# A change to a kernel

A Trainium2 kernel in raw Bass. Each change is traced through the code before it is run; then its result is given, and at the end why.

## The inputs

From the reference program:

~~~python
kernel_name = 'mk_macaron_d1_jaxref_r8_c2b3c5'
~~~

The reference program's inputs, by name, type and shape:

~~~text
L0_attn_x: float32 [16, 256, 128]
L0_attn_Wq: float32 [128, 128]
L0_attn_bq: float32 [128]
L0_attn_Wk: float32 [128, 128]
L0_attn_bk: float32 [128]
L0_attn_Wv: float32 [128, 128]
L0_attn_bv: float32 [128]
L0_attn_Wo: float32 [128, 128]
L0_attn_bo: float32 [128]
L0_ffn_w1_w: float32 [512, 128]
L0_ffn_w1_s: float32 [512]
L0_ffn_w2_w: float32 [512, 128]
L0_ffn_w2_s: float32 [512]
L0_ffn_h1_w: float32 [512, 512]
L0_ffn_h1_s: float32 [512]
L0_ffn_h2_w: float32 [512, 512]
L0_ffn_h2_s: float32 [512]
L0_ffn_w3_w: float32 [128, 512]
L0_ffn_w3_s: float32 [128]
~~~

## The kernel

This version passes the check below. Parts that the changes do not touch are left out, as marked.

~~~python
from contextlib import ExitStack
import concourse.bass as bass
from concourse import mybir
F32 = mybir.dt.float32
F32R = mybir.dt.float32r
I32 = mybir.dt.int32
ALU = mybir.AluOpType
ACT = mybir.ActivationFunctionType
AX = mybir.AxisListType
P = 128
BANKS = 8
TOK = 512
TT = TOK // P
HT = 4
SLOTS = 4
# ... lines 16 to 21 left out
SEQ = 256
# ... lines 23 to 27 left out
UNITS = 16
# ... lines 29 to 38 left out
CREDIT = 2
# ... lines 40 to 43 left out
def macaron_kernel(nc, x, w_ffn, w_att, s12, sg, s3, bqk, bv, bo, eye, sel, low_rows, out):
    NT = x.shape[0] // P
    NB = NT // TT
    NP = NB // 2
    NBATCH = x.shape[0] // SEQ
    NPAIR = NBATCH // 2
# ... lines 50 to 53 left out
    with ctx:
# ... lines 55 to 58 left out
        bank = [ctx.enter_context(nc.psum_tensor(f"bank{i}", [P, 512], F32)) for i in range(BANKS)]
# ... lines 60 to 67 left out
        BQK = sb("BQK", [P, 2])
# ... lines 69 to 96 left out
        silu = sb("silu", [P, SLOTS, TOK], F32, ffn)
        full = sb("full", [P, SLOTS, TOK], F32, ffn)
# ... lines 99 to 120 left out
        qk_full = sb("qk_full", [P, 2, 2 * SEQ], F32, att)
# ... lines 122 to 147 left out
        xlo_done = sem("xlo_done")
# ... lines 149 to 153 left out
        h_lo = sem("h_lo")
        hid_mm = sem("hid_mm")
        g_hi = sem("g_hi")
        g_lo = sem("g_lo")
        out_mm = sem("out_mm")
        y_scaled = sem("y_scaled")
        y_back = sem("y_back")
        x_added = sem("x_added")
# ... lines 162 to 175 left out
        q_full = sem("q_full")
        k_full = sem("k_full")
# ... lines 178 to 184 left out
        max_twice = sem("max_twice")
# ... lines 186 to 199 left out
        att_added = sem("att_added")
# ... lines 201 to 205 left out
        XN1 = NB + NPAIR
        L1_TILES = HT * 2
        HID_TILES = HT * 4
# ... lines 209 to 223 left out
        def in_step(u, prev, own=True):
            at = [(0, u - SKEW)] if own else []
            if prev:
                at.append((1, u - SKEW + UNITS))
            return [(d, v) for d, v in at if 0 <= v < UNITS + 4]
        def used_last(banks, prev, u):
            before = prev + banks[:u]
            return next((d for d in range(1, len(before) + 1) if before[-d] == banks[u]), u + 1)
# ... lines 232 to 240 left out
        def _(sp):
# ... lines 242 to 256 left out
            for dst, src in ((BQK[:, :], bqk), (BO[:, :], bo.partition_broadcast(P)), (WA[:, :, :], w_att),
# ... lines 258 to 275 left out
            sp.wait_ge(h_lo, NB * HT)
# ... lines 277 to 282 left out
            def next_pair(i, par):
                write_qk(i + 2, par)
                for bb in range(2):
                    sp.wait_ge(b_mm, 2 * UNITS * i + UNITS * (bb + 1))
# ... lines 287 to 292 left out
            with sp.Fori(0, NP) as i:
                sp.wait_ge(x_added, NB + 2 * i + 2 + CREDIT)
# ... lines 295 to 297 left out
        def _(pool):
# ... lines 299 to 324 left out
            def norms(first, last, width):
                with pool.Fori(first, last) as n:
# ... lines 327 to 340 left out
            pool.wait_ge(out_mm, NB)
            clear_v(1)
            def add_bias(b):
                pool.wait_ge(att_added, b + 1)
                xs = X[:, bass.ds(2 * b, 2), :]
                pool.tensor_tensor(xs, xs, BO[:, :].unsqueeze(1).broadcast_to([P, 2, P]), op=ALU.add)\
                    .then_inc(bias_added, 1)
            def max_again(b, bb):
                for qt in range(2):
                    pool.wait_ge(max_done, UNITS * b + 8 * qt + 8)
                    by_lane = neg_max[:, bb, qt, :].rearrange("p (i r) -> p i r", i=LANES)
                    top = by_lane[:, :, 0:DEEP]
                    pool.tensor_tensor(by_lane[:, :, HEADS:HEADS + DEEP], top, by_lane[:, :, DEEP:2 * DEEP], op=ALU.add)\
                        .then_inc(max_twice, 1)
            def low_part(q, w):
                pool.wait_ge((q_hi, k_hi)[w], q + 1)
                pool.tensor_tensor(qk[:, 2 * w + 1, :], qk_full[:, w, :], qk[:, 2 * w, :].bitcast(F32),
                                   op=ALU.subtract).then_inc((q_lo, k_lo)[w], 1)
            def low_parts(q):
                low_part(q, 0)
                low_part(q, 1)
            def norm_for(i):
# ... lines 363 to 368 stand in the diff
            low_parts(2)
            pool.wait_ge(bias_set, 1)
            with pool.Fori(1, NPAIR - 2) as i:
                max_again(2 * i, 0)
                add_bias(2 * i - 2)
                norm_for(i)
                max_again(2 * i + 1, 1)
                add_bias(2 * i - 1)
                low_parts(i + 2)
            max_again(NBATCH - 4, 0)
            add_bias(NBATCH - 6)
            max_again(NBATCH - 3, 1)
            add_bias(NBATCH - 5)
            max_again(NBATCH - 2, 0)
            add_bias(NBATCH - 4)
            max_again(NBATCH - 1, 1)
            rsqrt_steps(NORMS1, K * NORMS1)
            with pool.Fori(NBATCH - 3, NBATCH) as b:
                add_bias(b)
            norms(NORMS1 + 1, NORMS1 + NP, 8)
        @block.scalar
        def _(act):
            A = nc.scalar
            A.sem_inc(g_hi, CREDIT)
            A.sem_inc(exp_done, CREDIT)
            def weight_hi(k):
                act.wait_ge(w_in[k], 16)
                A.activation(part_of(WH, k), raw_of(k), ACT.Copy).then_inc(w_hi, 1)
            def split_x(n, j, of=None):
                act.wait_ge(xT_done, n + 1)
                A.activation(x_hi[:, j, :], bank[of or 6 + j][:, :], ACT.Copy).then_inc(xhi_done, 1)
            def product_hi(n0, t):
                act.wait_ge(h_full, n0 + t + 1)
                A.activation(act_hi[0][:, t // HT, t % HT, :], silu[:, t % SLOTS, :], ACT.Copy).then_inc(h_hi, 1)
            def layer1(n0, between={}):
                for t in range(L1_TILES):
                    act.wait_ge(gate_mm, n0 + t + 1)
                    wait(act, h_lo, n0 + t - SLOTS + 1)
                    A.activation(silu[:, t % SLOTS, :], bank[GATE_BANKS[t]][:, :], ACT.Silu,
                                 scale=S12[:, 0, t % HT:t % HT + 1]).then_inc(silu_done, 1)
                    if t >= 1:
                        product_hi(n0, t - 1)
                    if t in between:
                        between[t]()
            def hidden(n0, layer, j, between={}):
                for t in range(HT):
                    n = n0 + t
                    act.wait_ge(hid_mm, n + 1)
                    act.wait_ge(g_lo, n + 1)
                    A.activation(full[:, t, :], bank[4 + t % 2][:, :], ACT.Gelu,
                                 scale=SG[:, layer, t:t + 1])
                    A.activation(act_hi[1 + layer][:, j, t, :], bank[4 + t % 2][:, :], ACT.Gelu,
                                 scale=SG[:, layer, t:t + 1]).then_inc(g_hi, 1)
                    if t in between:
                        between[t]()
# ... lines 424 to 436 stand in the diff
                act.wait_ge(v_mm, q + 1)
                A.activation(v_cols(par)[:, :, 0:HD], bank[of][:, :].rearrange("p (n c) -> p n c", c=HD), ACT.Copy)\
                    .then_inc(v_set, 1)
            def x_to_sbuf(q, of=6):
                act.wait_ge(a_xT, q + 1)
                A.activation(xT[:, :], bank[of][:, :], ACT.Copy).then_inc(a_xT_sb, 1)
            def high_q(q, of=7):
                act.wait_ge(q_mm, q + 1)
                wait(act, qk_written, WRITES * q)
                A.activation(qk[:, 0, :], bank[of][:, :], ACT.Identity, bias=BQK[:, 0:1]).then_inc(q_hi, 1)
            def high_k(q, of=6):
                act.wait_ge(k_mm, q + 1)
                A.activation(qk[:, 2, :], bank[of][:, :], ACT.Identity, bias=BQK[:, 1:2]).then_inc(k_hi, 1)
            def ffn_phase(f):
                t1, t2, nb = f * NB * HT, f * NP * HID_TILES, f * NB
                def body(i, first=False, more=True):
# ... lines 453 to 459 stand in the diff
                        act.wait_ge(att_in, 16 * N_ATT_CONSTS)
                        A.activation(SEL[:, :, :], xT[:, :].rearrange("p (j k) -> p j k", j=DEEP), ACT.Copy)\
                            .then_inc(sel_set, 1)
# ... lines 463 to 474 stand in the diff
                    hidden(g + 3 * HT, 1, 1)
                    if more:
                        layer1(t1 + L1_TILES * (i + 1))
                    else:
                        output(nb + 2 * i, 0)
                        if into_att:
# ... lines 481 to 488 stand in the diff
                    split_x(nb, 0)
                    weight_hi(2)
                    split_x(nb + 1, 1)
                    weight_hi(3)
                    act.wait_ge(consts_in, 16 * N_CONSTS)
# ... lines 494 to 500 stand in the diff
                body(NP - 1, more=False)
            ffn_phase(0)
            def exp_unit(b, bb, v):
                act.wait_ge(b_mm, UNITS * b + v + 1)
                act.wait_ge(pv_mm, GROUPS * b + v // 4 - 2 + 1 + CREDIT)
                A.activation(probs[:, v % 8, :], bank[B_BANKS[bb][v]][:, :], ACT.Exp, scale=SCALE)\
                    .then_inc(exp_done, 1)
            def evacuate_o(b):
                act.wait_ge(pv_mm, GROUPS * b + GROUPS + CREDIT)
                A.activation(oT[:, :, :], bank[4][:, :], ACT.Copy).then_inc(o_out, 1)
            def top_max(b):
                act.wait_ge(m_T, b + 1)
                A.activation(m_top[:, :], bank[6][:, 0:SEQ], ACT.Copy, scale=LOW_ROWS[:, 0:1]).then_inc(m_hi, 1)
            def o_to_sbuf(b):
                act.wait_ge(on_T, b + 1)
                A.activation(onT[:, :], bank[6][:, 0:SEQ], ACT.Copy).then_inc(on_T_sb, 1)
            def attend(b, bb, prev=True, prev2=True, own=True, steps=UNITS, ahead=None, v_pair=None):
                for u in range(steps):
# ... lines 519 to 525 stand in the diff
                    if u == 3 and prev2:
                        o_to_sbuf(b - 2)
                    if u == 9 and v_pair is not None:
                        set_v(*v_pair)
                    if u == 7 and ahead is not None:
                        x_to_sbuf(ahead)
                    if u in (9, 11) and ahead is not None:
# ... lines 533 to 542 stand in the diff
            att_body(0, 0, first=True)
            att_body(1, 1)
            with act.Fori(1, NPAIR // 2 - 1) as n:
                att_body(2 * n, 0)
                att_body(2 * n + 1, 1)
            att_body(NPAIR - 2, 0, ahead=False)
            att_body(NPAIR - 1, 1, ahead=False, more=False)
            attend(NBATCH, 0, own=False, steps=SKEW + 4)
            ffn_phase(1)
        @block.vector
        def _(dve):
            D = nc.vector
            D.sem_inc(g_lo, SLOTS)
            D.sem_inc(x_added, CREDIT)
            def weight_lo(k):
                dve.wait_ge(w_hi, k + 1)
                D.tensor_tensor(part_of(WL, k), raw_of(k), part_of(WH, k).bitcast(F32), op=ALU.subtract)\
                    .then_inc(w_lo, 1)
            def weight_lo_max(k):
                if k < 2:
                    dve.wait_ge(w_lo, k + 1)
                else:
                    dve.wait_ge(w_lo_rest, k - 1)
# ... lines 566 to 608 left out
            def low_x(n, j, of=None):
                dve.wait_ge(xhi_done, n + 1)
                D.tensor_tensor(x_lo[:, j, :], bank[of or 6 + j][:, :], x_hi[:, j, :].bitcast(F32), op=ALU.subtract)\
                    .then_inc(xlo_done, 1)
            def product_lo(n0, t):
                dve.wait_ge(h_hi, n0 + t + 1)
                D.tensor_tensor(act_lo[0][:, t // HT, t % HT, :], silu[:, t % SLOTS, :],
                                act_hi[0][:, t // HT, t % HT, :].bitcast(F32), op=ALU.subtract)\
                    .then_inc(h_lo, 1)
            def layer1(n0, between={}):
                for t in range(L1_TILES):
                    dve.wait_ge(silu_done, n0 + t + 1)
                    dve.wait_ge(up_mm, n0 + t + 1)
                    D.scalar_tensor_tensor(out=silu[:, t % SLOTS, :], in0=bank[UP_BANKS[t]][:, :],
                                           scalar=S12[:, 1, t % HT:t % HT + 1], in1=silu[:, t % SLOTS, :],
                                           op0=ALU.mult, op1=ALU.mult).then_inc(h_full, 1)
                    if t >= 1:
                        product_lo(n0, t - 1)
                    if t in between:
                        between[t]()
            def hidden(n0, layer, j, between=()):
                for t in range(HT):
                    dve.wait_ge(g_hi, n0 + t + 1 + CREDIT)
                    D.tensor_tensor(act_lo[1 + layer][:, j, t, :], full[:, t, :],
                                    act_hi[1 + layer][:, j, t, :].bitcast(F32), op=ALU.subtract)\
                        .then_inc(g_lo, 1)
                    for step in between[t:t + 1]:
                        step()
            def residual(n, tile0, j):
                dve.wait_ge(y_back, n + 1)
                xs = X[:, bass.ds(tile0, TT), :]
                D.tensor_tensor(xs, bank[6 + j][:, :].rearrange("p (t d) -> p t d", t=TT), xs, op=ALU.add)\
                    .then_inc(x_added, 1)
            def low_qk(q, c, of=None):
                hi, lo, b = ((q_hi, q_lo, 7), (k_hi, k_lo, 6))[c // 2]
                b = of or b
                dve.wait_ge(hi, q + 1)
                D.scalar_tensor_tensor(out=qk[:, c + 1, :], in0=bank[b][:, :],
                                       scalar=BQK[:, c // 2:c // 2 + 1], in1=qk[:, c, :].bitcast(F32),
                                       op0=ALU.add, op1=ALU.subtract).then_inc(lo, 1)
            def set_bias():
                dve.wait_ge(bv_out, 1)
                D.tensor_tensor(BO[:, :], bank[3][:, 0:P], BO[:, :], op=ALU.add).then_inc(bias_set, 1)
            def max_unit(b, bb, u, banks=None):
                dve.wait_ge(a_mm, UNITS * b + u + 1)
# ... lines 654 to 676 left out
                                    o_sum[:, qt, :, 0:3].unsqueeze(3).broadcast_to([P, 4, 3, HD]), op=ALU.mult)
                D.tensor_tensor(o_rows(3, 4)[:, :, :, 0, :], o_of(1)[:, :, :, 0:HD],
                                o_sum[:, :, :, 3].unsqueeze(3).broadcast_to([P, 2, 4, HD]), op=ALU.mult)\
                    .then_inc(o_norm, 1)
            def add_att(b, tile0):
                dve.wait_ge(y_mm, b + 1)
                xs = X[:, bass.ds(tile0, 2), :]
                D.tensor_tensor(xs, bank[6][:, 0:SEQ].rearrange("p (t d) -> p t d", t=2), xs, op=ALU.add)\
                    .then_inc(att_added, 1)
            def ffn_phase(f):
                t1, t2, nb, n0 = f * NB * HT, f * NP * HID_TILES, f * NB, f * NORMS1
                def body(i, first=False, more=True, before_last=False):
                    g = t2 + HID_TILES * i
                    into_att = f == 0 and not more
                    n, tile0 = n0 + i + 1, 8 * i + 8
                    steps = norm_steps(n, tile0) if more else []
                    for step in steps[0:1]:
                        step()
                    def first_step():
                        product_lo(t1 + L1_TILES * i, L1_TILES - 1)
                        for step in steps[1:2]:
                            step()
# ... lines 699 to 707 stand in the diff
                    if more:
                        normalise(n, tile0, 0)
                        normalise(n, tile0 + 4, 4)
                    att_steps = norm_steps(NP, 0) if before_last else []
# ... lines 712 to 718 stand in the diff
                    if before_last:
# ... lines 720 to 742 stand in the diff
                        step()
                    weight_lo(0)
                    weight_lo(1)
                    normalise(n0, 0, 0)
                    normalise(n0, 4, 4)
                    low_x(nb, 0)
                    weight_lo_max(0)
                    weight_lo_max(1)
                    low_x(nb + 1, 1)
                    dve.wait_ge(consts_in, 16 * N_CONSTS)
                    D.tensor_scalar(S3H[:, :], S3[:, :], 0.5, None, ALU.mult).then_inc(s3_half, 1)
                    side = {t: lambda k=t + 2: weight_lo_max(k) for t in range(5)}
                    layer1(t1, side | {5: all_lo_max, 6: take_flag})
                    dve.wait_ge(max_cleared, 1)
                    dve.wait_ge(x_rest_in, 16 * (NP - 1))
                    dve.wait_ge(att_in, 16 * N_ATT_CONSTS)
                else:
                    b = NBATCH - 1
                    layer1(t1, {0: lambda: norm_o(b), 1: lambda: scale_o(b), 5: lambda: add_att(b, 2 * b)})
                    dve.wait_ge(bias_added, NBATCH)
                body(0, first=True)
                with dve.Fori(1, NP - 2 if f == 0 else NP - 1) as i:
# ... lines 765 to 767 left out
                body(NP - 1, more=False)
            ffn_phase(0)
            def attend(b, bb, prev=True, prev2=True, more=True, steps=(), steps_at=7, norm=None, norm_at=3):
                for u in range(UNITS):
                    if more:
# ... lines 773 to 782 left out
                    if u >= steps_at:
                        for step in steps[u - steps_at:u - steps_at + 1]:
                            step()
                    if u == TOKENS + 1 and prev:
                        norm_o(b - 1)
                    if u == TOKENS + 2 and prev:
                        scale_o(b - 1)
            def att_body(i, par, ahead=True, more=True, first=False):
                if ahead:
                    q = i + 2
                    steps, norm = norm_steps(norm_of(q), 4 * q, 4), (norm_of(q), 4 * q, 4)
                else:
                    steps, norm = (), None
                attend(2 * i, 0, prev=not first, prev2=not first, steps=steps)
                if more:
                    attend(2 * i + 1, 1, prev2=not first, norm=norm)
                else:
                    attend(2 * i + 1, 1, more=False, steps=norm_steps(NORMS1, 0, biased=4), steps_at=2,
                           norm=(NORMS1, 0, 8), norm_at=10)
            att_body(0, 0, first=True)
            att_body(1, 1)
            with dve.Fori(1, NPAIR // 2 - 1) as n:
                att_body(2 * n, 0)
# ... lines 806 to 814 stand in the diff
            T = nc.tensor
            T.sem_inc(pv_mm, CREDIT)
            MM = T.matmul
            def split_mm(dst, w, xs, general):
                todo = [(wh, part) for (wh, _), (xh, xl) in zip(w, xs) for part in (xh, xl)]
                if general:
                    todo += [(wl, part) for (_, wl), (xh, xl) in zip(w, xs) for part in (xh, xl)]
                for k, (a, b) in enumerate(todo):
                    ins = MM(dst, a, b, start=k == 0, stop=k == len(todo) - 1)
                return ins
            def w_of(c, t):
                return WH[:, c, P * t:P * t + P], WL[:, c, P * t:P * t + P]
            def layer1(n0, nblk, general, between={}):
                for t in range(L1_TILES):
                    j, n = t // HT, n0 + t
                    if t % HT == 0:
                        pe.wait_ge(xlo_done, nblk + j + 1)
                    xs = [(x_hi[:, j, :], x_lo[:, j, :])]
                    last = n - 3 if t >= 3 else n - 2
                    if t != 2:
                        wait(pe, silu_done, last + 1)
                    split_mm(bank[GATE_BANKS[t]][:, :], [w_of(C_W1, t % HT)], xs, general).then_inc(gate_mm, 1)
                    if t != 2:
                        wait(pe, h_full, last + 1)
                    split_mm(bank[UP_BANKS[t]][:, :], [w_of(C_W2, t % HT)], xs, general).then_inc(up_mm, 1)
                    if t in between:
                        between[t]()
            def inputs_of(layer, j):
                return [(act_hi[layer][:, j, k, :], act_lo[layer][:, j, k, :]) for k in range(HT)]
            def hidden(n0, layer, j, ready_sem, ready, general, between={}):
                pe.wait_ge(ready_sem, ready)
                xs = inputs_of(layer, j)
                c0 = (C_H1, C_H2)[layer]
                for t in range(HT):
                    pe.wait_ge(g_hi, n0 + t + 1)
                    split_mm(bank[4 + t % 2][:, :], [w_of(c0 + k, t) for k in range(HT)], xs, general)\
                        .then_inc(hid_mm, 1)
                    if t in between:
                        between[t]()
            def output(nblk, j, g_ready, general):
                pe.wait_ge(g_lo, g_ready + SLOTS)
                split_mm(bank[6 + j][:, :], [w_of(C_W3, k) for k in range(HT)], inputs_of(2, j), general)\
                    .then_inc(out_mm, 1)
            def transpose_x(nx, j, to=None):
                pe.wait_ge(xn_done, nx + 1)
                for t in range(TT):
                    ins = T.transpose(bank[to or 6 + j][:, P * t:P * t + P], xn[:, 4 * j + t, :], EYE[:, :])
                ins.then_inc(xT_done, 1)
            def transpose_y(nblk, j):
                pe.wait_ge(y_scaled, nblk + 1)
                for t in range(TT):
                    ins = T.transpose(bank[6 + j][:, P * t:P * t + P], yT[:, j, P * t:P * t + P], EYE[:, :])
                ins.then_inc(y_back, 1)
            def transpose_att(q, t0, to=6):
                pe.wait_ge(xn_done, NB + q + 1)
# ... lines 870 to 872 left out
            def project_q(q, to=7):
                pe.wait_ge(a_xT_sb, q + 1)
                MM(bank[to][:, :], WA[:, 0, :], xT[:, :], start=True, stop=True).then_inc(q_mm, 1)
            def project_k(q, to=6):
                pe.wait_ge(a_xT_sb, q + 1)
                MM(bank[to][:, :], WA[:, 1, :], xT[:, :], start=True, stop=True).then_inc(k_mm, 1)
# ... lines 879 to 883 left out
            def max_scores(b, par, bb, u, banks, prev):
                qt, jj, lane = a_unit(u)
                rows = slice(32 * lane, 32 * lane + 32)
                wait(pe, max_done, UNITS * b + u - used_last(banks, prev, u) + 1)
# ... lines 888 to 892 left out
            def scores(b, par, bb, v):
                jj, kt, lane = b_unit(v)
                rows = slice(32 * lane, 32 * lane + 32)
                wait(pe, exp_done, UNITS * b + v - used_last(B_BANKS[bb], B_BANKS[1 - bb], v) + 1 + CREDIT)
# ... lines 897 to 902 left out
            def weigh(b, par, bb, g, kt):
                pe.wait_ge(exp_done, UNITS * b + 4 * g + 2 * kt + 2 + CREDIT)
# ... lines 905 to 933 left out
                pe.wait_ge(on_T_sb, b + 1)
                for qt in range(2):
                    dst = bank[6][:, P * qt:P * qt + P]
                    ins = MM(dst, onT[:, P * qt:P * qt + P], WA[:, 3, :], start=True, stop=True)
                ins.then_inc(y_mm, 1)
            def ffn_bodies(f, general):
                t1, t2, nb, nx = f * NB * HT, f * NP * HID_TILES, f * NB, f * XN1
                def body(i, first=False, more=True):
                    g = t2 + HID_TILES * i
                    hl = t1 + L1_TILES * i
                    into_att = f == 0 and not more
                    def tokens():
                        pe.wait_ge(h_full, hl + L1_TILES)
                        pe.wait_ge(bv_spread, 1)
                        MM(bank[3][:, 0:P], BVB[:, :], WA[:, 3, :], start=True, stop=True).then_inc(bv_out, 1)
                        transpose_att(0, 0, 0)
                    def entry(*us):
                        for u in us:
                            if u == 0:
                                pe.wait_ge(qk_loaded[0], LOADS)
                            if u == 1:
                                pe.wait_ge(v_set, 1)
# ... lines 956 to 985 stand in the diff
                            pe.wait_ge(g_hi, g + 4 * HT + CREDIT)
                        def output_b():
                            pe.wait_ge(xlo_done, nb + 2 * i + 4)
                            output(nb + 2 * i + 1, 1, g + 4 * HT, general)
                        layer1(hl + L1_TILES, nb + 2 * i + 2, general, {1: output_a, 4: output_b})
                    else:
                        pe.wait_ge(x_added, nb + 2 * i + CREDIT)
                        output(nb + 2 * i, 0, g + 3 * HT, general)
# ... lines 994 to 1016 stand in the diff
                with pe.Fori(1, NP - 1) as i:
                    body(i)
                body(NP - 1, more=False)
            def ffn_phase(f, low_weights):
                if f == 0:
                    pe.wait_ge(eye_in, 16)
                    transpose_x(0, 0)
                    transpose_x(1, 1)
                    pe.wait_ge(w_lo, 2)
                    def sum_low_max():
                        pe.wait_ge(ones_set, 1)
                        pe.wait_ge(lo_reduced, len(W_GROUPS) + 1)
                        MM(bank[6][0:1, 0:1], ONES[:, 0:1], lo_max[:, len(W_GROUPS):len(W_GROUPS) + 1],
                           start=True, stop=True).then_inc(flag_sum, 1)
                    layer1(0, 0, True)
                    sum_low_max()
                    pe.wait_ge(flag_set, 1)
                    pe.reg_load(low_weights, flag[0:1, 0:1].bitcast(I32))
                with pe.If_ne(low_weights, 0):
                    ffn_bodies(f, True)
                with pe.Else():
                    ffn_bodies(f, False)
            low_weights = T.alloc_register("low_weights")
            ffn_phase(0, low_weights)
            def attend(b, pair, par, bb, prev=True, prev2=True, own=True, more=True, steps=UNITS,
                       ahead=None, v_pair=None):
                npar, nbb = (par, 1) if bb == 0 else (1 - par, 0)
                ppar, pbb = (par, 0) if bb == 1 else (1 - par, 1)
                if more:
                    of = pair + 1 - nbb
                    pe.wait_ge(qk_loaded[2 * npar + nbb], LOADS // 2 * (of - npar) + LOADS)
                def rows_of_max():
                    if prev2:
                        pe.wait_ge(o_norm, b - 1)
                    elif prev:
# ... lines 1052 to 1057 stand in the diff
                        at = (b - d, par, bb) if d == 0 else (b - d, ppar, pbb)
                        if d == 0 and v == 0:
                            pe.wait_ge(m_lo, b + 1)
                        if v < UNITS:
                            scores(*at, v)
                        if d == in_step(u, prev, own)[-1][0] and u == 1 and own:
                            rows_of_max()
                        if v >= 7 and v % 4 == 3:
                            weigh(*at, v // 4 - 1, 0)
                            weigh(*at, v // 4 - 1, 1)
                    if u == 1 and own and not prev:
                        rows_of_max()
                    if u == 3 and prev2:
                        if own:
                            pe.wait_ge(m_lo, b + 1)
                        else:
                            pe.wait_ge(o_norm, b - 1)
# ... lines 1075 to 1083 stand in the diff
                            pe.wait_ge(att_added, b - 1)
                        pe.wait_ge(m_lo, b + 1)
                        project_v(v_pair, 6)
                    if u == 7 and ahead is not None:
                        if prev2:
                            pe.wait_ge(att_added, b - 1)
                        pe.wait_ge(m_lo, b + 1)
                        pe.wait_ge(v_set, pair + 2)
                        transpose_att(ahead, 0, 6)
# ... lines 1093 to 1103 stand in the diff
                            pe.wait_ge(att_added, b - 1)
                        tokens_of_o(b - 1)
            def att_body(i, par, ahead=True, more=True, first=False):
                attend(2 * i, i, par, 0, prev=not first, prev2=not first, v_pair=i + 1 if more else None)
                attend(2 * i + 1, i, par, 1, prev2=not first, more=more, ahead=i + 2 if ahead else None)
            att_body(0, 0, first=True)
            att_body(1, 1)
            with pe.Fori(1, NPAIR // 2 - 1) as n:
                att_body(2 * n, 0)
                att_body(2 * n + 1, 1)
            att_body(NPAIR - 2, 0, ahead=False)
            att_body(NPAIR - 1, 1, ahead=False, more=False)
            attend(NBATCH, NPAIR, 0, 0, own=False, more=False, steps=SKEW + 4)
            ffn_phase(1, low_weights)
def kernel(**inputs):
    import numpy as np
    import concourse.bacc as bacc
    from concourse.bass_utils import run_bass_kernel_spmd
    g = {k.removeprefix("L0_"): np.asarray(v) for k, v in inputs.items()}
    x = g["attn_x"]
    def columns(v):
        return v.reshape(-1, P).T
# ... lines 1126 to 1158 left out
~~~

## The check

Each version is built for the chip and then run in the instruction-level simulator with its race detector on. The run must end, and the outputs must be finite and agree with the reference within bounds. A version can fail by a data race, a semaphore race, a deadlock, NaN or inf, wrong values, a read of memory that it has not written, or a refusal by the build. The simulator fills memory that was never written with NaN and refuses most reads of bytes that still belong to an earlier tile. The race detector takes semaphore waits and drains, with what follows from them, as order. Queue order serves between TensorE's matmuls and transposes, except in the row-tile case below; on another engine it does not order a compute instruction's write after an earlier compute instruction's read, whatever the distance. It also counts as data races, when nothing orders them, two engines on one PSUM bank and 32-partition quadrant, reads included; two matmuls from different row tiles of one tiling mode into one bank and quadrant; and two Pool instructions in which different Q7 cores both read or both write the same 16 partitions, the cores being counted from each operand's start partition. A wait on an engine's compute instruction covers its earlier compute instructions. Most reads of SBUF or PSUM bytes last written under another tensor's name are refused, padding included.

## Change 1, to the kernel above

~~~diff
--- before.py
+++ after.py
@@ -363,6 +363,7 @@
                 n = norm_of(i + 2)
                 rsqrt_steps(n, K * n, 4)
             pool.wait_ge(att_in, 16 * N_ATT_CONSTS)
+            low_parts(1)
             max_again(0, 0)
             norm_for(0)
             max_again(1, 1)
@@ -424,13 +425,13 @@
             def output(n, j):
                 act.wait_ge(out_mm, n + 1)
                 A.activation(yT[:, j, :], bank[6 + j][:, :], ACT.Copy, scale=S3H[:, 0:1]).then_inc(y_scaled, 1)
-            def full_part(q, w):
+            def full_part(q, w, of=6):
                 act.wait_ge((q_mm, k_mm)[w], q + 1)
                 act.wait_ge(qk_written, WRITES * q)
-                A.activation(qk_full[:, w, :], bank[6][:, :], ACT.Identity, bias=BQK[:, w:w + 1])\
+                A.activation(qk_full[:, w, :], bank[of][:, :], ACT.Identity, bias=BQK[:, w:w + 1])\
                     .then_inc((q_full, k_full)[w], 1)
             def high_part(q, w):
-                act.wait_ge((q_full, k_full)[w], q - 1)
+                act.wait_ge((q_full, k_full)[w], q)
                 A.activation(qk[:, 2 * w, :], qk_full[:, w, :], ACT.Copy).then_inc((q_hi, k_hi)[w], 1)
             def set_v(q, par, of=6):
                 act.wait_ge(v_ready, par + 1)
@@ -453,7 +454,9 @@
                     g = t2 + HID_TILES * i
                     into_att = f == 0 and not more
                     before = nb + 2 * i - 2
-                    side = {0: lambda: product_hi(t1 + L1_TILES * i, L1_TILES - 1)}
+                    def last_product():
+                        product_hi(t1 + L1_TILES * i, L1_TILES - 1)
+                    side = {0: last_product}
                     if not first:
                         side |= {1: lambda: output(before, 0), 2: lambda: output(before + 1, 1)}
                     if into_att:
@@ -463,12 +466,17 @@
                         A.activation(BVB[:, :], EYE[:, :], ACT.Identity, scale=0.0, bias=BV[:, 0:1])\
                             .then_inc(bv_spread, 1)
                         def first_x_to_sbuf():
+                            last_product()
                             act.wait_ge(sel_set, 1)
                             x_to_sbuf(0, 0)
-                        side[3] = first_x_to_sbuf
+                        def first_k():
+                            high_k(0, 2)
+                            output(before, 0)
+                        side = {0: first_x_to_sbuf, 1: lambda: high_q(0, 1), 2: first_k,
+                                3: lambda: output(before + 1, 1)}
                     hidden(g, 0, 0, side)
-                    hidden(g + HT, 0, 1, {1: lambda: high_q(0, 1), 2: lambda: high_k(0, 2)} if into_att else {})
-                    hidden(g + 2 * HT, 1, 0, {0: lambda: set_v(0, 0, 3)} if into_att else {})
+                    hidden(g + HT, 0, 1, {3: lambda: set_v(0, 0, 3)} if into_att else {})
+                    hidden(g + 2 * HT, 1, 0)
                     if more:
                         split_x(nb + 2 * i + 2, 0)
                         split_x(nb + 2 * i + 3, 1)
@@ -481,8 +489,10 @@
                             x_to_sbuf(1, 4)
                         output(nb + 2 * i + 1, 1)
                         if into_att:
-                            high_q(1, 5)
-                            high_k(1, 4)
+                            full_part(1, 0, 5)
+                            high_part(1, 0)
+                            full_part(1, 1, 4)
+                            high_part(1, 1)
                 if f == 0:
                     weight_hi(0)
                     weight_hi(1)
@@ -494,7 +504,7 @@
                     layer1(t1, {t: lambda k=t + 4: weight_hi(k) for t in range(3)})
                     act.wait_ge(s3_half, 1)
                 else:
-                    layer1(t1, {3: lambda: o_to_sbuf(NBATCH - 1)})
+                    layer1(t1, {0: lambda: evacuate_o(NBATCH - 1), 3: lambda: o_to_sbuf(NBATCH - 1)})
                 body(0, first=True)
                 with act.Fori(1, NP - 1) as i:
                     body(i)
@@ -519,7 +529,7 @@
                     for d, v in in_step(u, prev, own):
                         if v < UNITS:
                             exp_unit(b - d, (bb + d) % 2, v)
-                        if v == UNITS + 3:
+                        if v == UNITS + 3 and own:
                             evacuate_o(b - d)
                     if u == 1 and own:
                         top_max(b)
@@ -533,10 +543,9 @@
                         full_part(ahead, (u - 9) // 2)
                     if u in (10, 12) and ahead is not None:
                         high_part(ahead, (u - 10) // 2)
-                    if u == steps - 1 and not own:
+                    if u in (1, 2) and not own:
                         act.wait_ge(qk_written, WRITES * NPAIR)
-                        split_x(NB, 0)
-                        split_x(NB + 1, 1, 5)
+                        split_x(NB + u - 1, u - 1, (1, 5)[u - 1])
             def att_body(i, par, ahead=True, more=True, first=False):
                 attend(2 * i, 0, prev=not first, prev2=not first, v_pair=(i + 1, 1 - par) if more else None)
                 attend(2 * i + 1, 1, prev2=not first, ahead=i + 2 if ahead else None)
@@ -699,9 +708,9 @@
                     def entry_max(*us):
                         for u in us:
                             max_unit(0, 0, u, ENTRY_BANKS)
-                    hidden(g, 0, 0, [first_step] + ([lambda: None, set_bias] if into_att else steps[2:]))
-                    hidden(g + HT, 0, 1, [lambda: None, lambda: low_qk(0, 0, 1), lambda: low_qk(0, 2, 2)]
-                           if into_att else ())
+                    hidden(g, 0, 0, [first_step] + ([set_bias, lambda: low_qk(0, 0, 1), lambda: low_qk(0, 2, 2)]
+                                                    if into_att else steps[2:]))
+                    hidden(g + HT, 0, 1)
                     if not first:
                         residual(nb + 2 * i - 2, 8 * i - 8, 0)
                         residual(nb + 2 * i - 1, 8 * i - 4, 1)
@@ -712,7 +721,8 @@
                     for step in att_steps[0:1]:
                         step()
                     hidden(g + 2 * HT, 1, 0, att_steps[1:] if before_last else
-                           ())
+                           [lambda: None, lambda: entry_max(0), lambda: entry_max(1, 2), lambda: entry_max(3)]
+                           if into_att else ())
                     if more:
                         low_x(nb + 2 * i + 2, 0)
                         low_x(nb + 2 * i + 3, 1)
@@ -720,23 +730,17 @@
                         hidden(g + 3 * HT, 1, 1, [lambda: None, lambda: None, lambda: normalise(NP, 0, 0),
                                                   lambda: normalise(NP, 4, 4)])
                     elif into_att:
-                        hidden(g + 3 * HT, 1, 1, [lambda: entry_max(0, 1), lambda: entry_max(2),
-                                                  lambda: entry_max(3, 4), lambda: entry_max(5)])
+                        hidden(g + 3 * HT, 1, 1, [lambda: entry_max(4, 5), lambda: entry_max(6),
+                                                  lambda: entry_max(7, 8), lambda: entry_max(9)])
                     else:
                         hidden(g + 3 * HT, 1, 1)
                     if more:
                         layer1(t1 + L1_TILES * (i + 1))
                     else:
                         if into_att:
-                            entry_max(6, 7, 8)
-                            low_qk(1, 0, 5)
+                            entry_max(10, 11, 12, 13, 14, 15)
                         residual(nb + 2 * i, 8 * i, 0)
-                        if into_att:
-                            entry_max(9, 10)
-                            low_qk(1, 2, 4)
                         residual(nb + 2 * i + 1, 8 * i + 4, 1)
-                        if into_att:
-                            entry_max(11, 12, 13, 14, 15)
                 if f == 0:
                     dve.wait_ge(x_in, 16)
                     for step in norm_steps(n0, 0):
@@ -806,9 +810,9 @@
                 att_body(2 * n + 1, 1)
             att_body(NPAIR - 2, 0, ahead=False)
             att_body(NPAIR - 1, 1, ahead=False, more=False)
+            low_x(NB, 0, 1)
+            low_x(NB + 1, 1, 5)
             add_att(NBATCH - 2, 2 * NBATCH - 4)
-            low_x(NB, 0)
-            low_x(NB + 1, 1, 5)
             ffn_phase(1)
         @block.tensor
         def _(pe):
@@ -956,30 +960,23 @@
                             max_scores(0, 0, 0, u, ENTRY_BANKS, ())
                     pe.wait_ge(h_full, hl + 6)
                     before = nb + 2 * i - 2
-                    hidden(g, 0, 0, h_lo, hl + HT, general, {2: tokens} if into_att else {})
+                    hidden(g, 0, 0, h_lo, hl + HT, general,
+                           {0: tokens, 1: lambda: project_q(0, 1), 2: lambda: project_k(0, 2)} if into_att else {})
                     back = {} if first else {0: lambda: transpose_y(before, 0),
                                              1: lambda: transpose_y(before + 1, 1)}
-                    def entry_q():
-                        if not first:
-                            transpose_y(before, 0)
-                        project_q(0, 1)
-                    def entry_k():
-                        if not first:
-                            transpose_y(before + 1, 1)
-                        project_k(0, 2)
                     def entry_v():
                         pe.wait_ge(bias_set, 1)
                         project_v(0, 3)
-                    hidden(g + HT, 0, 1, h_lo, hl + 2 * HT, general,
-                           {0: entry_q, 1: entry_k, 3: entry_v} if into_att else back)
-                    hidden(g + 2 * HT, 1, 0, g_lo, g + HT + SLOTS, general)
+                    hidden(g + HT, 0, 1, h_lo, hl + 2 * HT, general, back | ({2: entry_v} if into_att else {}))
+                    hidden(g + 2 * HT, 1, 0, g_lo, g + HT + SLOTS, general,
+                           {1: lambda: entry(0), 2: lambda: entry(1, 2), 3: lambda: entry(3)} if into_att else {})
                     if more:
                         for j in range(2):
                             pe.wait_ge(x_added, nb + 2 * i - 1 + j + CREDIT)
                             transpose_x(nx + 2 * i + 2 + j, j)
                     hidden(g + 3 * HT, 1, 1, g_lo, g + 2 * HT + SLOTS, general,
-                           {0: lambda: entry(0, 1), 1: lambda: entry(2), 2: lambda: entry(3, 4),
-                            3: lambda: entry(5)} if into_att else {})
+                           {0: lambda: entry(4, 5), 1: lambda: entry(6), 2: lambda: entry(7, 8),
+                            3: lambda: entry(9)} if into_att else {})
                     if more:
                         def output_a():
                             output(nb + 2 * i, 0, g + 3 * HT, general)
@@ -994,23 +991,21 @@
                         if into_att:
                             pe.wait_ge(g_hi, NP * HID_TILES + CREDIT)
                             transpose_att(1, 4, 4)
-                            entry(6)
+                            entry(10, 11)
                         output(nb + 2 * i + 1, 1, g + 4 * HT, general)
                         if into_att:
                             project_q(1, 5)
-                            entry(7, 8)
+                            entry(12, 13)
+                            project_k(1, 4)
+                            entry(14, 15)
                         transpose_y(nb + 2 * i, 0)
-                        if into_att:
-                            project_k(1, 4)
-                            entry(9, 10)
                         transpose_y(nb + 2 * i + 1, 1)
-                        if into_att:
-                            entry(11, 12, 13, 14, 15)
                 if f == 1:
                     b = NBATCH - 1
                     def tokens():
-                        pe.wait_ge(xlo_done, NB + 2)
+                        pe.wait_ge(att_added, b)
                         tokens_of_o(b)
+                    pe.wait_ge(xlo_done, NB + 2)
                     layer1(t1, nb, general, {1: tokens, 3: lambda: transpose_o(b), 4: lambda: project_out(b)})
                     pe.wait_ge(att_added, NBATCH)
                 body(0, first=True)
@@ -1052,6 +1047,9 @@
                         pe.wait_ge(v_set, pair + 2)
                     max_rows(b, bb)
                 for u in range(steps):
+                    if u == 0 and own and not prev:
+                        pe.wait_ge(q_full, 1)
+                        pe.wait_ge(k_full, 1)
                     if more:
                         max_scores(b + 1, npar, nbb, u, A_BANKS[nbb], A_BANKS[bb] if prev else ENTRY_BANKS)
                     for d, v in in_step(u, prev, own):
@@ -1075,9 +1073,8 @@
                         transpose_o(b - 2)
                     if u == 5 and prev2:
                         project_out(b - 2)
-                    if u == steps - 1 and not own:
-                        pe.wait_ge(att_added, b - 1)
-                        transpose_x(XN1, 0)
+                    if u == UNITS - 1 and not more and own:
+                        transpose_x(XN1, 0, 1)
                         transpose_x(XN1 + 1, 1, 5)
                     if u == 9 and v_pair is not None:
                         if prev2:
@@ -1093,11 +1090,11 @@
                     if u == 9 and ahead is not None:
                         project_q(ahead, 6)
                     if u == 11 and ahead is not None:
-                        pe.wait_ge(q_full, ahead - 1)
+                        pe.wait_ge(q_full, ahead)
                         project_k(ahead, 6)
                     if u == TOKENS and own and prev:
                         if ahead is not None:
-                            pe.wait_ge(k_full, ahead - 1)
+                            pe.wait_ge(k_full, ahead)
                         elif v_pair is not None:
                             pe.wait_ge(v_set, v_pair + 1)
                         elif prev2:
~~~

### Trace

1. Hunks in diff order.
- Pool gains `low_parts(1)` before `max_again(0, 0)` (qk, qk_full, q_lo, k_lo).
- ACT `full_part` takes a bank, and `high_part` waits q_full/k_full at q instead of q-1.
- ACT last FFN1 body: q, k and x steps move into `hidden(g)`, `set_v` to `hidden(g + HT)` t=3, and pair 1 uses full_part/high_part on banks 5 and 4.
- ACT FFN2: `evacuate_o(NBATCH - 1)` moves into layer1 t=0 (bank 4, oT). `split_x` moves to u=1,2 of the drain, from banks 1 and 5.
- DVE last body: set_bias and low_qk move earlier. Entry maxima start in `hidden(g + 2 * HT)`, units 10..15 now precede both residuals, and low_qk(1) goes. `low_x` precedes the last `add_att`, from banks 1 and 5.
- PE: tokens, q, k, v and entry units move earlier. `transpose_x` goes to u=15 of the last batch (banks 1, 5). The xlo_done wait precedes layer1, q_full/k_full waits enter at u=0 of batch 0, and the `ahead` counts shift.

2. Do the q_full/k_full counts agree? Pair 1 is now the first through `full_part`, so q_full is 1 after q=1, 2 after q=2, and NPAIR-1 at the last. `high_part(q, w)` waits q, and PE waits `ahead`. Both match. q_hi gets 1 from `high_q(0, 1)` and 2 from `high_part(1, 0)`; Pool `low_part(1, 0)` waits 2. q_lo likewise gets 1 from DVE and 2 from Pool. `full_part(2)` waits `qk_written, WRITES * 2`, which needs pair 1's low parts, so qk_full is not overwritten under Pool's read. The counts close.

3. Can Pool `low_parts(1)` block the chain? It needs k_hi 2, hence k_mm 2, hence PE `project_k(1, 4)`, which follows entry(12, 13). Those need only max_done from DVE `entry_max`, which does not need Pool's `low_parts(1)`. No cycle in the printed lines.

4. Does the earlier entry chain deadlock? PE `hidden(g)` t=0 then tokens: h_full hl+8 comes from the previous DVE layer1, and bv_spread from ACT before its hidden. ACT t=0 runs last_product, then `x_to_sbuf(0, 0)` on the a_xT that tokens posts. PE t=1 projects q and ACT t=1 takes it; t=2 does k. DVE t=1 set_bias has bv_out, and t=2,3 low_qk have q_hi and k_hi 1. ACT `output(before, 0)` at t=2 has out_mm from the preceding layer1, and transpose_y in `hidden(g + HT)` then finds y_scaled. entry_v at t=2 waits bias_set, already posted, and set_v at t=3 has v_mm 1. The v_ready producer is left out. entry(0) at `hidden(g + 2 * HT)` t=1 needs qk_loaded, fed from q_lo and k_lo. The order is satisfiable.

5. Are banks 4 and 5 free when attention starts? `project_q(1, 5)` and `project_k(1, 4)` are read by full_part alone. Batch 0 has prev=False and own=True, so u=0 waits `q_full, 1` and `k_full, 1`. ACT's reads are finished there.

6. FFN2 entry. `transpose_x(XN1, 0, 1)` at u=15 of batch NBATCH-1 waits xn_done, and DVE normalises at norm_at=10 without needing PE past u=15. ACT reads the same banks 1 and 5, and DVE low_x does too. PE waits `xlo_done, NB + 2` before layer1, so its tiles cannot hit unread banks 1 and 5. tokens after t=1 waits `att_added, b`, which DVE posts after its low_x pair. ACT's evacuate_o after t=0 needs only pv_mm, so no cycle. Whether B_BANKS or early gate banks hold 1, 5 or 4 is in left-out lines.

7. Overlays: qk_full is now written while yT is still to be transposed. The placement of yT against the att region is left out, so no finding can rest on it.

8. The last FFN1 block on DVE. Before, the order was units 6–8, residual 0, units 9–10, residual 1, units 11–15. Now it is `entry_max(10, 11, 12, 13, 14, 15)`, then `residual(nb + 2 * i, 8 * i, 0)`, then residual 1. Residual 0 reads `bank[6 + j]`, j=0, and so bank 6; it waits y_back, which PE posts after entry(14, 15).
What relied on the old order? Max_done 16 used to mean that both residual reads were behind it. Now max_done 16 is posted before residual 0 begins.

9. Who writes bank 6 next? ACT `top_max(0)` waits m_T and reads `bank[6][:, 0:SEQ]`, so `max_rows(0, 0)` fills bank 6 on PE. It is called from rows_of_max, in batch 0 at `if u == 1 and own and not prev`. With prev and prev2 false, rows_of_max takes neither its o_norm nor its v_set wait.

10. Is there another wait that covers residual 0? PE after transpose_y: the qk_loaded[1] wait (DMA), q_full 1 and k_full 1 (ACT; full_part depends on q_mm, k_mm and qk_written, none of which follow the residual), then max_scores of batch 1 for u=0,1. Those wait `UNITS * b + u - used_last + 1`: 17-d at u=0 and 18-d at u=1. At u=1, d=1 would need A_BANKS to repeat one bank on consecutive units; with d of 2 or more the wait is at most 16, again before the residual. The u=0 wait is at most 16 anyway.
Pool's max_twice: max_again(0, 0) waits max_done 8 and 16, and low_parts(1) before it waits ACT only. No x_added there. PE's last x_added wait, `nb + 2 * i + CREDIT`, covers the previous body's residuals alone. m_lo would cover it, but it comes after max_rows.

11. Could timing save it? The Pool hop makes the write late, but the detector wants order by semaphore. PE writing bank 6 while VectorE reads it is also a same-bank, same-quadrant pair; the Trainium skill's PSUM page says the hardware does not arbitrate there and raises a collision. The body of max_rows is left out; a wait in it on max_done or max_twice does not cover the residual. Only an unseen wait on x_added or another later DVE increment would.

12. Weighing: counts, credits and the new bank 4/5 waits hold. The reordering of residual behind the entry maxima removes the order that the printed lines show between DVE's bank 6 read and batch 0's max_rows write, and it applies on every schedule. The forecast is a data race on bank 6 at the start of attention, with the unseen max_rows body as the main doubt.

Verdict before the run: it fails with a data race (chance of passing: 35 in 100).

### Result

The version failed with a data race.

~~~text
PsumBankConflict: PSUM bank conflict (core 0): PE WRITE(bank6) and the earlier DVE READ(bank6) both use PSUM bank 6, partitions 0-31, and nothing orders them: the earlier instruction is DVE instruction #319 and engine PE is only synchronized with DVE instructions through #318.
Prior Instruction I-2993 : DVE TensorTensor wait:S[y_back]>=7 out=[dt.float32@X_set+3072:[[4096, 128], [1, 512]]] in=[dt.float32@bank6_set:[[512, 128], [1, 512]], dt.float32@X_set+3072:[[4096, 128], [1, 512]]] op=AluOpType.add  update:S[x_added]++1
Current Instruction I-6565 :  PE Matmult wait:S[max_twice]>=2 out=[dt.float32@bank6_set:[[512, 128], [1, 128]]] in=[dt.float32@EYE_set:[[128, 128], [1, 128]], dt.float32@neg_max_set:[[512, 128], [1, 128]]] start_tensor_calc=True stop_tensor_calc=True is_transpose=True tile_size=(128, 128) tile_position=(0, 0) 
~~~

## Trying a fix

Steps 8 to 10 found this fault. The DVE read, waiting `y_back` 7, is residual 0 of the last FFN1 body on bank 6; the PE write, waiting `max_twice` 2, is `max_rows(0, 0)`. PE needs a wait for `x_added` at `NB + CREDIT`, which covers bank 7 too.

~~~diff
--- before.py
+++ after.py
@@ -1049,4 +1049,5 @@
                 for u in range(steps):
                     if u == 0 and own and not prev:
+                        pe.wait_ge(x_added, NB + CREDIT)
                         pe.wait_ge(q_full, 1)
                         pe.wait_ge(k_full, 1)
~~~

The last FFN1 residual brings `x_added` to `NB + CREDIT`, so both bank reads precede batch 0's PE writes. No cycle arises: DVE needs `entry(14, 15)` and both `transpose_y` calls, all issued before the wait. The count cannot be exceeded before FFN2. The remaining risk is a later fault that this one hid, such as banks 1 and 5 at the FFN2 entry, whose score banks are left out. Chance of passing: 74 in 100.

The patched version passed the check.

The pass confirms that `x_added` at `NB + CREDIT` orders the reported pair; the patched version was not run on a chip. It cures the fault but orders more than that pair needs: batch 1's units 0 and 1 now wait for both residuals. Whether one of those units writes bank 7, and so needs residual 1 done, stands in left-out lines. Naming `max_rows(0, 0)` rests on its left-out body; the message's transpose of `neg_max` into bank 6 after `max_twice` 2 fits it. "precede batch 0's PE writes" is too wide: the `entry` calls already wrote batch 0's scores.

## Why change 1 failed

The deciding rule comes from the check and the Trainium skill's PSUM page: accesses of two engines to one bank and quadrant must be ordered, and TensorE queue order does not hold a PE write back until a VectorE read is done. In the passing kernel `entry_max(11, 12, 13, 14, 15)` followed both residuals, so `max_done` 16, and Pool's post after it, implied both bank reads.

On a chip. The page says the hardware does not arbitrate but raises a collision and may return wrong reads, so a chip is exposed too; whether the two actually overlap in time was not run.

The trace in hindsight. Steps 8 to 10 decided it, and they hold. Step 1 is loose in one place: the x step was already in `hidden(g)`, at t=3, and only moves to t=0. PE's last `x_added` wait before the change's attention is `nb + 2 * i + CREDIT` with nb=0, i=3 and NP=4, hence 8, while residual 0 of that body posts 9 and residual 1 posts 10, which is `NB + CREDIT`.

Step 9 inferred bank 6 from `top_max`, the body of `max_rows` being left out, and the message settles the bank. The m_lo remark in step 10, the overlay in step 7 and the bank lists in step 6 rest on left-out lines. The first failure left them open; the patched version passes with those parts unchanged, so the check found no second fault there.

To carry over. When work on one engine is reordered around a semaphore post, list what that post used to cover for other engines, and check that each later conflicting access on another engine is still ordered after the work that moved behind the post. Between two engines, any two accesses to one PSUM bank and quadrant conflict, reads included, and elsewhere two accesses of theirs to the same bytes conflict when at least one of the two writes.
